# A change to a kernel

A Trainium2 kernel in raw Bass. Each change is traced through the code before it is run; then its result is given, and at the end why.

## The inputs

The reference program's inputs, by name, type and shape:

~~~text
x: float32 [32, 128, 128]
cond_1024: float32 [32, 128]
L0_cond_weight: float32 [128, 128]
L0_attn_W_qkv: float32 [128, 3072]
L0_attn_W_out: float32 [1024, 128]
L0_cond2_W_f: float32 [128, 128]
L0_cond2_b_f: float32 [128]
L0_cond2_W_i: float32 [128, 128]
L0_cond2_b_i: float32 [128]
L0_cond2_W_h: float32 [128, 128]
L0_cond2_b_h: float32 [128]
L0_ffn_cn_w1: float32 [128, 128]
L0_ffn_cn_b1: float32 [128]
L0_ffn_cn_w2: float32 [128, 64]
L0_ffn_cn_b2: float32 [64]
L0_ffn_cn_w3: float32 [64, 32]
L0_ffn_cn_b3: float32 [32]
L0_ffn_cn_w4: float32 [32, 1]
L0_ffn_cn_b4: float32 [1]
L0_ffn_gc_w1: float32 [128, 64]
L0_ffn_gc_b1: float32 [64]
L0_ffn_gc_w2: float32 [64, 32]
L0_ffn_gc_b2: float32 [32]
L0_ffn_gc_w3: float32 [32, 1]
L0_ffn_gc_b3: float32 [1]
L0_ffn_adaptive_range: float32 [1]
L1_cond_gate_w: float32 [384, 4]
L1_cond_gate_b: float32 [4]
L1_cond_time_w: float32 [128, 8]
L1_cond_time_b: float32 [8]
L1_cond_ew1: float32 [4, 128, 512]
L1_cond_eb1: float32 [4, 512]
L1_cond_ew2: float32 [4, 512, 128]
L1_cond_eb2: float32 [4, 128]
L1_cond_sw1: float32 [128, 512]
L1_cond_sb1: float32 [512]
L1_cond_sw2: float32 [512, 128]
L1_cond_sb2: float32 [128]
L1_attn_Wq: float32 [128, 128]
L1_attn_bq: float32 [128]
L1_attn_Wk: float32 [128, 128]
L1_attn_bk: float32 [128]
L1_attn_Wv: float32 [128, 128]
L1_attn_bv: float32 [128]
L1_attn_gamma: float32 [128]
L1_attn_beta: float32 [128]
L1_cond2_base_layer: float32 [128, 128]
L1_cond2_w1: float32 [128, 128]
L1_cond2_b1: float32 [128]
L1_cond2_w2: float32 [128, 2048]
L1_cond2_b2: float32 [2048]
L1_cond2_ln_g: float32 [128]
L1_cond2_ln_b: float32 [128]
L1_ffn_slot_init: float32 [64, 128]
L1_ffn_w1: float32 [256, 64]
L1_ffn_b1: float32 [64]
L1_ffn_w2: float32 [64, 64]
L1_ffn_b2: float32 [64]
L1_ffn_tau: float32 [1]
L1_ffn_Wih: float32 [384, 128]
L1_ffn_Whh: float32 [384, 128]
L1_ffn_bih: float32 [384]
L1_ffn_bhh: float32 [384]
L1_ffn_wq: float32 [128, 32]
L1_ffn_bq: float32 [32]
L1_ffn_wk: float32 [128, 32]
L1_ffn_bk: float32 [32]
L1_ffn_wv: float32 [128, 128]
L1_ffn_bv: float32 [128]
L1_ffn_ln_g: float32 [128]
L1_ffn_ln_b: float32 [128]
L1_ffn_wvp: float32 [128, 128]
L1_ffn_bvp: float32 [128]
L1_ffn_wo: float32 [128, 128]
L1_ffn_bo: float32 [128]
~~~

## The kernel

This version passes the check below. Parts that the changes do not touch are left out, as marked.

~~~python
from contextlib import ExitStack
import math
import numpy as np
import concourse.bass as bass
from concourse import mybir
F32 = mybir.dt.float32
F32R = mybir.dt.float32r
ALU = mybir.AluOpType
ACTF = mybir.ActivationFunctionType
AX = mybir.AxisListType
B, T, D = 32, 128, 128
N = B * T
# ... lines 13 to 38 left out
    def wait_ge(self, sem, value):
        if value > self.met.get(sem.num, 0):
            self.eng.wait_ge(sem, value)
            self.met[sem.num] = value
def build(nc, xT_d, w_d, out_d):
    ctx = ExitStack()
    with ctx:
        def sb(name, shape, dt=F32):
            return ctx.enter_context(nc.sbuf_tensor(name, shape, dt))
        def signal(name):
            return ctx.enter_context(nc.semaphore(name))
        PB = [ctx.enter_context(nc.psum_tensor(f"PB{i}", [128, 512], F32)) for i in range(8)]
        W = sb("W", [128, WIDE - FIRST])
# ... lines 52 to 58 stand in the diff
        def w(name, rows=128, a=0, b=None):
            o, c = OFF[name]
            b = c if b is None else b
            if o < FIRST:
                return W1[0:rows, o + a:o + b]
            return W[0:rows, o - FIRST + a:o - FIRST + b]
        taken = [0]
# ... lines 66 to 72 stand in the diff
            area["AR"] = scope.enter_context(nc.sbuf_tensor(f"AR_{label}", [128, cols], F32))
            area["RR"] = scope.enter_context(nc.sbuf_tensor(f"RR_{label}", [128, rcols], F32R)) if rcols else None
# ... lines 75 to 85 left out
        pe, act, dve, pool, sp = Lane(nc.tensor), Lane(nc.scalar), Lane(nc.vector), Lane(nc.gpsimd), Lane(nc.sync)
        CH = 8
        def cs(tile, c, n=512):
            return tile[:, c * n:(c + 1) * n]
        def v4(ap):
            return ap.rearrange("p (b t) -> p b t", b=4)
        def v8(ap):
            return ap.rearrange("p (b s) -> p b s", b=8)
        def over(ap, axis, shape):
            return ap.unsqueeze(axis).broadcast_to(shape)
        ident = w("ident")
# ... lines 97 to 114 left out
        taken[0] = 0
        c_eps8, c_eps5 = sm(1), sm(1)
        taken[0] = 8
# ... lines 118 to 153 left out
        through, drained = {}, {}
# ... lines 155 to 189 left out
        WEIGHTS = [(h, *x) for h in range(2) for x in (("wq", QWH, QWL, -0.125), ("wk", KWH, KWL, 1.0), ("wv", VWH, VWL, 1.0))]
        def act_weights(i):
            h, name, hi, lo, scale = WEIGHTS[i]
            act.wait_ge(s_wv if name == "wv" else s_wq, 16)
            nc.scalar.activation(cs(hi, h), cs(w(name), h), ACTF.Copy, scale=scale).then_inc(s_wh, 1)
        def dve_weights(i):
            h, name, hi, lo, scale = WEIGHTS[i]
# ... lines 197 to 236 left out
        def pe_v(v):
            c, g = split(v)
            sl = slice(g * 256, (g + 1) * 256)
# ... lines 240 to 313 left out
        def pe_y(j, parts=range(4)):
# ... lines 315 to 602 left out
        sc, tmod, lg, wbc = sm(4), sm(8), sm(4), sm(128)
# ... lines 604 to 613 left out
        s_lop, s_lod, s_dn, s_ty, s_pa = signal("hl_pool"), signal("hl_dve"), signal("down"), signal("down_out"), signal("acc")
# ... lines 615 to 617 left out
        s_qp, s_qt, s_qz = signal("q_mm"), signal("q_relu"), signal("spread_zero")
# ... lines 619 to 623 left out
        def passes3(key, sem, value, side=0):
# ... lines 625 to 719 left out
        def dve_couple(p, y, st, steps=range(4)):
# ... lines 721 to 824 left out
        def tokens(ap, x):
# ... lines 826 to 1144 left out
        def pool_layers():
# ... lines 1146 to 1148 left out
            for t in range(19):
# ... lines 1150 to 1152 left out
                    pool_couple(p, y, st)
                if 4 <= t < 14:
# ... lines 1155 to 1164 stand in the diff
            pool.wait_ge(s_hx, 1)
            for r in range(8):
                nc.gpsimd.tensor_copy(hx4[:, r, :, r:r + 1], hT.unsqueeze(2)).then_inc(s_hx, 1)
        def sp_layers():
            sp.wait_ge(s_qz, 2)
            sp.wait_ge(s_qt, 1)
            sp_spread(RAW[0], QS[0], s_q[0])
            sp.wait_ge(s_kx, 1)
# ... lines 1173 to 1178 left out
        QS = [later.enter_context(nc.sbuf_tensor("QS0", [128, 2048], F32, side="right")), w("ew2")]
        KR = [later.enter_context(nc.sbuf_tensor("KR0", [128, 2048], F32, side="right")), None]
# ... lines 1181 to 1195 left out
        KR[1] = ar(2048)
        XBP = [ar(128) for _ in range(2)]
        ar(4096)
        LN = [ar(512) for _ in range(2)]
# ... lines 1200 to 1209 left out
        bns = [sm(6) for _ in range(2)]
        smean, b1e = sm(1), sm(1)
        isq8 = float(1.0 / np.sqrt(8))
        s_S5, s_mx5, s_sub, s_ex5 = signal("S5"), signal("max5"), signal("less_max5"), signal("exp5")
        s_T5, s_cp5, s_pv5, s_ov = signal("T5"), signal("pt5"), signal("pv5"), signal("vy_zero")
        s_o5, s_oT, s_nd, s_na, s_nb = signal("o5"), signal("o5T"), signal("norm5"), signal("norm5_add"), signal("norm5_stats")
# ... lines 1216 to 1233 stand in the diff
                yield FINISH[i], c
        through5, drained5 = {}, {4: [], 6: []}
        def passes5(key, first, sem, value):
            through5[key] = first, len(drained5[first])
            drained5[first].append((sem, value))
        def plan_aside(what, c):
            if what == "query":
                passes5(("q", c), 4, s_qt, c + 1)
            if what == "key":
                passes5(("ks", c), 6, s_kx, c + 1)
                passes5(("k", c), 4, s_kt, c + 1)
            if what == "tokens":
                passes5(("x", c), 4, s_xc, c + 1)
            if what == "b1":
                passes5("b1", 6, s_b1, 3)
            if what == "factors":
# ... lines 1250 to 1257 stand in the diff
                passes5(("B", c), 6, s_fd, 3 * c + 3)
        def plan_asides(s):
# ... lines 1260 to 1287 left out
        def bank5(key):
            first, n = through5[key]
            return PB[first + n % 2]
        def pe_drained5(key):
            first, n = through5[key]
            if n >= 2:
                pe.wait_ge(*drained5[first][n - 2])
# ... lines 1295 to 1335 left out
        def pe_PV5(q):
            pe.wait_ge(s_ov, q % 3 + 1)
            pe.wait_ge(s_vy, 2 * q + 2)
            pe_drained5(("o", q))
# ... lines 1340 to 1346 left out
        def act_o5(q):
            act.wait_ge(s_oT, q - 1)
            act.wait_ge(s_pv5, q + 1)
            nc.scalar.activation(OT5[q % 2], bank5(("o", q))[:, :], ACTF.Copy).then_inc(s_o5, 1)
        def pe_oT(q):
            pe_drained5(("oT", q))
# ... lines 1353 to 1356 left out
        def dve_norm5(q):
            c, b, n = q // 4, q % 4, 4 * q
            o3 = bank5(("oT", q))[:, :].rearrange("p (h v) -> p h v", h=16)
            r, sl = rc5[q % 2], cs(LN[c % 2], b, 128)
            dve.wait_ge(s_xm, 3 * c + 3)
            dve.wait_ge(s_oT, q + 1)
            nc.vector.tensor_scalar(r.unsqueeze(2), o3[:, :, 8:9], iqm[:, q:q + 1], None, ALU.add).then_inc(s_nd, 1)
            dve.wait_ge(s_nd, n + 1)
# ... lines 1365 to 1371 stand in the diff
            c, b = q // 4, q % 4
            sl = cs(LN[c % 2], b, 128)
            pool.wait_ge(s_xc, c + 1)
            pool.wait_ge(s_nd, 4 * q + 4)
            nc.gpsimd.tensor_tensor(sl, sl, cs(X2[c % 2], b, 128), ALU.add).then_inc(s_na, 1)
        def dve_stats5(q):
            sl = cs(LN[q // 4 % 2], q % 4, 128)
            dve.wait_ge(s_na, q + 1)
            nc.vector.bn_stats(bns[q % 2], sl).then_inc(s_nb, 1)
            dve.wait_ge(s_nb, 2 * q + 1)
            nc.vector.bn_aggr(mv[:, 2 * q:2 * q + 2], bns[q % 2]).then_inc(s_nb, 1)
        def pe_v5(q):
            pe_drained5(("v", q))
            nc.tensor.matmul(bank5(("v", q))[:, 0:128], HF[:, q * 128:(q + 1) * 128], w("av"), start=True, stop=True).then_inc(s_vm, 1)
        def dve_v5(q):
            dve.wait_ge(s_vm, q + 1)
            dve.wait_ge(s_vy, 2 * (q - 2) + 1)
            nc.vector.tensor_tensor(VT[q % 2], bank5(("v", q))[:, 0:128], w("bv"), ALU.add).then_inc(s_vt, 1)
# ... lines 1390 to 1400 left out
        def act_query5(c):
# ... lines 1402 to 1407 left out
        def act_key5(c):
# ... lines 1409 to 1416 left out
        def act_tokens5(c):
# ... lines 1418 to 1435 left out
        def pe_factors(i):
# ... lines 1437 to 1443 left out
            else:
                hh = i - 1
# ... lines 1446 to 1463 left out
        def dve_b1(i):
# ... lines 1465 to 1468 left out
            nc.vector.tensor_tensor(b1e[0:64, :], bank5("b1")[0:64, 0:1], w("fb1", 64), ALU.add).then_inc(s_b1, 1)
        def pool_root5(c):
            q0, n = 4 * c, 5 * c
            pool.wait_ge(s_nb, 2 * (q0 + 3) + 2)
            nc.gpsimd.tensor_scalar(rstd[:, q0:q0 + 4].unsqueeze(2), m3[:, q0:q0 + 4, 1:2], 1e-8, None, ALU.add).then_inc(s_fl, 1)
            nc.gpsimd.tensor_scalar(lmean[:, q0:q0 + 4].unsqueeze(2), m3[:, q0:q0 + 4, 0:1], -1.0, None, ALU.mult).then_inc(s_fl, 1)
            pool.wait_ge(s_fl, n + 1)
            nc.gpsimd.tensor_tensor(rstd[:, q0:q0 + 4], rstd[:, q0:q0 + 4], mhalf, ALU.pow).then_inc(s_fl, 1)
            pool.wait_ge(s_fl, n + 3)
            nc.gpsimd.tensor_tensor(lmean[:, q0:q0 + 4], lmean[:, q0:q0 + 4], rstd[:, q0:q0 + 4], ALU.mult).then_inc(s_fl, 1)
            nc.gpsimd.tensor_tensor(cs(XF, c), cs(XF, c), w("beta").broadcast_to([128, 512]), ALU.add).then_inc(s_fl, 1)
        def act_apply5(c):
            act.wait_ge(s_fl, 5 * c + 4)
            for b in range(4):
                q, sl = 4 * c + b, cs(LN[c % 2], b, 128)
                t = nc.scalar.activation(sl, sl, ACTF.Identity, bias=lmean[:, q:q + 1], scale=rstd[:, q:q + 1])
            t.then_inc(s_ln, 1)
        def pe_gamma5(c):
            pe_drained5(("T", c))
            pe.wait_ge(s_ln, c + 1)
            for b in range(4):
                mm = nc.tensor.transpose(bank5(("T", c))[:, b * 128:(b + 1) * 128], cs(LN[c % 2], b, 128), ident)
# ... lines 1491 to 1516 stand in the diff
            pe_drained5(("B", c))
            nc.tensor.matmul(bank5(("B", c))[:, :], w("base"), cs(XF, c), start=True, stop=False)
            pe.wait_ge(s_facd, 3)
            pe.wait_ge(s_fd, 3 * c + 2)
# ... lines 1521 to 1527 stand in the diff
                if what in table:
                    table[what](c)
# ... lines 1530 to 1532 left out
        MR = [place(14592 + 256 * c, 256) for c in range(8)]
        ATT = place(14592, 2048)
        ALPHA = place(16640, 2048)
        LG = [place(12288 + 256 * c, 256) for c in range(8)]
# ... lines 1537 to 1541 left out
        hn, wvo, bvo = place(22272, 64), place(22336, 128), place(22464, 128)
        gh = place(22592, 128)
# ... lines 1544 to 1549 stand in the diff
        pairs = [slice(p * 128, (p + 1) * 128) for p in range(4)]
# ... lines 1551 to 1557 stand in the diff
        s_ld = [signal(f"slots_dve{n}") for n in range(4)]
        s_ll = [signal(f"slots_pool{n}") for n in range(4)]
        s_gh = [signal(f"slots_hidden{n}") for n in range(4)]
# ... lines 1561 to 1570 stand in the diff
            for r in range(18):
                for what, c in ROUNDS.get(r, [("steps", r)]):
                    if what == "steps":
                        for n in range(4):
                            if 3 <= r - BEGIN[n] + 3 < 17:
                                yield "step", n, r - BEGIN[n] + 3
                    else:
                        yield what, c, 0
        def pe_order():
            yield "setup", 0, 0
            yield "hidden", 0, 0
            yield "hidden", 1, 0
            for c in (2, 3, 4, 5, 6):
                yield "hidden", c, 0
            yield "logits", 0, 0
            yield "logits", 1, 0
            yield "tokens", 0, 0
# ... lines 1588 to 1594 stand in the diff
            yield "logits", 3, 0
            yield "hidden", 7, 0
            yield "logits", 4, 0
            yield from rounds()
# ... lines 1599 to 1605 left out
        def passes7(key, sem, value):
            b = ring7[turn7[0] % len(ring7)]
            turn7[0] += 1
            through7[key], before7[key] = b, last7[b]
            last7[b] = (sem, value)
        def plan_step(n, i):
            la, ld = s_la[n], s_ld[n]
# ... lines 1613 to 1625 left out
            if i == 9:
                for p in range(4):
                    passes7(("sc", n, p), ld, 13 + p)
            if i == 10:
                passes7(("pT", n), la, 11)
                passes7(("sT", n), la, 12)
# ... lines 1632 to 1643 stand in the diff
                    passes7("hn", s_s7d, 11)
                    passes7("vo", s_s7d, 12)
# ... lines 1646 to 1652 stand in the diff
                    passes7(("at", c), s_att, c + 1)
                if what == "add":
# ... lines 1655 to 1658 left out
        def bank7(key):
            return PB[through7[key]]
        def pe_drained7(key):
            pe.wait_ge(*before7[key])
        def pe_hidden(c):
            pe_drained7(("hid", c))
            pe.wait_ge(s_fd, 3 * c + 3)
            nc.tensor.matmul(bank7(("hid", c))[0:64, :], w("fw1a"), cs(HF, c), start=True, stop=True).then_inc(s_hm, 1)
        def act_hidden(c):
# ... lines 1668 to 1670 left out
            nc.scalar.activation(H1s[c][0:64, :], bank7(("hid", c))[0:64, :], ACTF.Gelu, bias=b1e[0:64, :]).then_inc(s_h1g, 1)
        def pe_logits(c):
            pe.wait_ge(s_h1o, 1)
            pe.wait_ge(s_h1g, c + 1)
            pe_drained7(("lg", c))
            for b in range(4):
                mm = nc.tensor.matmul(bank7(("lg", c))[:, b * 64:(b + 1) * 64], H1s[c][0:65, b * 128:(b + 1) * 128], w("fw2", 65), start=True, stop=True)
            mm.then_inc(s_lg, 1)
        def dve_top(c):
            i, lg7 = c % 2, bank7(("lg", c))[:, 0:256]
            dve.wait_ge(s_lg, c + 1)
# ... lines 1682 to 1714 stand in the diff
        def act_turn(c):
            act.wait_ge(s_at, c + 1)
            nc.scalar.activation(ATT[:, c * 256:(c + 1) * 256], bank7(("at", c))[:, 0:256], ACTF.Copy).then_inc(s_att, 1)
# ... lines 1718 to 1722 left out
        def act_tokens(c):
            act.wait_ge(s_pv5, NB5)
            act.wait_ge(s_xt, c + 1)
            nc.scalar.activation(XTM[:, 4 * c:4 * c + 4, 0:128], v4(bank7(("xt", c))[:, :]), ACTF.Copy).then_inc(s_xtm, 1)
        def pe_slots(n, i):
            T2, T3, SN, VV, VS = tiles[n]
            SI, T1 = cs(HF, 2 * n), cs(HF, 2 * n + 1)
            la, ld, lp = s_la[n], s_ld[n], s_lp[n]
# ... lines 1731 to 1737 stand in the diff
                    for p in range(2):
                        for hh in range(2):
                            q = 8 * n + 4 * hf + 2 * p + hh
                            mm = nc.tensor.matmul(out[64 * hh:64 * hh + 64, 129 * p:129 * p + 129], ALPHA[:, q * 64:(q + 1) * 64], XTM[:, q, :],
                                                  start=True, stop=True)
                    mm.then_inc(lp, 1)
            if i == 4:
# ... lines 1745 to 1748 left out
                mm.then_inc(lp, 1)
            if i == 5:
                pe.wait_ge(la, 1)
                for g in range(2):
                    pe_drained7((f"g{g}", n))
                    nc.tensor.matmul(bank7((f"g{g}", n))[:, :], w("wihT", 128, g * 128, (g + 1) * 128), SI, start=True, stop=True).then_inc(lp, 1)
            if i == 6:
                pe_drained7(("gn", n))
                nc.tensor.matmul(bank7(("gn", n))[:, :], w("wihT", 128, 256, 384), SI, start=True, stop=True).then_inc(lp, 1)
            if i == 8:
# ... lines 1759 to 1767 left out
                mm.then_inc(lp, 1)
            if i == 9:
                for p in range(4):
                    pe_drained7(("sc", n, p))
                pe.wait_ge(la, 6)
# ... lines 1773 to 1775 left out
                mm.then_inc(lp, 1)
            if i == 10:
                pe_drained7(("pT", n))
                pe.wait_ge(la, 10)
                for p in range(4):
                    mm = nc.tensor.transpose(bank7(("pT", n))[:, pairs[p]], T3[:, pairs[p]], ident)
                mm.then_inc(lp, 1)
# ... lines 1783 to 1785 left out
                mm.then_inc(lp, 1)
            if i == 11:
                pe_drained7(("pv", n))
                pe.wait_ge(ld, 12)
                pe.wait_ge(la, 11)
                for p in range(4):
                    mm = nc.tensor.matmul(bank7(("pv", n))[:, pairs[p]], SI[:, pairs[p]], VV[:, pairs[p]], start=True, stop=True)
# ... lines 1793 to 1806 stand in the diff
            if i >= 15:
                c = 2 * n + i - 15
# ... lines 1809 to 1821 stand in the diff
            SI, T1 = cs(HF, 2 * n), cs(HF, 2 * n + 1)
            la, ld, lp = s_la[n], s_ld[n], s_lp[n]
            dn7, mx7, sm7, rs7, bn7, mv7 = stats[n]
            if i == 4:
                act.wait_ge(lp, 3)
                nc.scalar.activation(SI, bank7(("siT", n))[:, :], ACTF.Copy).then_inc(la, 1)
            if i == 5:
                act.wait_ge(s_s7d, 8)
                act.wait_ge(s_gh[n], 1)
                nc.scalar.activation(T1, T1, ACTF.Tanh, bias=br, scale=0.5).then_inc(la, 1)
                act.wait_ge(s_gh[n], 2)
                nc.scalar.activation(T2, T2, ACTF.Tanh, bias=bz, scale=0.5).then_inc(la, 1)
            if i == 6:
                act.wait_ge(ld, 8)
                nc.scalar.activation(T3, T1, ACTF.Tanh, bias=bih[:, 2:3]).then_inc(la, 1)
            if i == 8:
                act.wait_ge(s_s7d, 9)
                act.wait_ge(ld, 11)
                act.wait_ge(lp, 8)
                nc.scalar.activation(T1[:, 0:128], bank7(("qk", n))[:, 0:128], ACTF.Identity, bias=nq, scale=-sc7).then_inc(la, 1)
                nc.scalar.activation(T2[:, 0:128], bank7(("qk", n))[:, 128:256], ACTF.Identity, bias=w("fbk")).then_inc(la, 1)
            if i == 9:
                for p in range(4):
                    act.wait_ge(ld, 13 + p)
                    nc.scalar.activation(T3[:, pairs[p]], T3[:, pairs[p]], ACTF.Exp, bias=mx7[:, p:p + 1], scale=-1.0,
                                         accum_out=sm7[:, p:p + 1]).then_inc(la, 1)
            if i == 10:
                act.wait_ge(lp, 11)
# ... lines 1850 to 1858 stand in the diff
            la, ld, lp = s_la[n], s_ld[n], s_lp[n]
            dn7, mx7, sm7, rs7, bn7, mv7 = stats[n]
            if i == 3:
                for hf in range(2):
                    b3 = bank7(("si", n, hf))[:, 0:258].rearrange("p (q d) -> p q d", d=129)
                    d2 = dn7[:, 2 * hf:2 * hf + 2]
                    dve.wait_ge(lp, 1 + hf)
                    nc.vector.tensor_scalar(d2.unsqueeze(2), b3[:, :, 128:129], 1e-8, None, ALU.add).then_inc(ld, 1)
                    dve.wait_ge(ld, 3 * hf + 1)
                    nc.vector.reciprocal(d2, d2).then_inc(ld, 1)
                    dve.wait_ge(ld, 3 * hf + 2)
                    nc.vector.tensor_tensor(T2[:, 256 * hf:256 * hf + 256].rearrange("p (q d) -> p q d", d=128), b3[:, :, 0:128],
                                            over(d2, 2, [128, 2, 128]), ALU.mult).then_inc(ld, 1)
            if i == 5:
                dve.wait_ge(s_s7d, 11)
                dve.wait_ge(lp, 4)
                nc.vector.tensor_tensor(v8(T1), v8(bank7(("g0", n))[:, :]), over(gh[:, 0:64], 1, [128, 8, 64]), ALU.add).then_inc(s_gh[n], 1)
                dve.wait_ge(lp, 5)
                nc.vector.tensor_tensor(v8(T2), v8(bank7(("g1", n))[:, :]), over(gh[:, 64:128], 1, [128, 8, 64]), ALU.add).then_inc(s_gh[n], 1)
            if i == 6:
                dve.wait_ge(s_s7d, 10)
                dve.wait_ge(la, 2)
                nc.vector.scalar_tensor_tensor(v8(T1), v8(T1), 1.0, over(hn, 1, [128, 8, 64]), ALU.add, ALU.mult).then_inc(ld, 1)
                dve.wait_ge(lp, 6)
                dve.wait_ge(ld, 7)
                nc.vector.tensor_tensor(T1, T1, bank7(("gn", n))[:, :], ALU.add).then_inc(ld, 1)
            if i == 7:
# ... lines 1886 to 1888 left out
                nc.vector.scalar_tensor_tensor(SN, T2, 1.0, SN, ALU.add, ALU.mult).then_inc(ld, 1)
                dve.wait_ge(ld, 10)
                nc.vector.scalar_tensor_tensor(SN, SN, 0.5, T3, ALU.mult, ALU.add).then_inc(ld, 1)
            if i == 8:
                dve.wait_ge(lp, 9)
                nc.vector.tensor_tensor(v4(VV), v4(bank7(("v", n))[:, :]), over(w("fbv"), 1, [128, 4, 128]), ALU.add).then_inc(ld, 1)
            if i == 9:
                dve.wait_ge(lp, 10)
# ... lines 1897 to 1899 left out
            if i == 10:
                dve.wait_ge(la, 10)
                nc.vector.reciprocal(sm7, sm7).then_inc(ld, 1)
            if i == 11:
                dve.wait_ge(la, 12)
                dve.wait_ge(lp, 13)
                dve.wait_ge(ld, 17)
                for p in range(4):
                    nc.vector.scalar_tensor_tensor(T1[:, pairs[p]], bank7(("pv", n))[:, pairs[p]], sm7[:, p:p + 1], T1[:, pairs[p]],
                                                   ALU.mult, ALU.add).then_inc(ld, 1)
                for p in range(4):
                    dve.wait_ge(ld, 18 + p)
                    nc.vector.bn_stats(bn7[:, 6 * p:6 * p + 6], T1[:, pairs[p]]).then_inc(ld, 1)
# ... lines 1913 to 1942 stand in the diff
                mm = nc.tensor.matmul(bank7("hn")[:, at:at + 64], w("whhT", 128, g * 128, (g + 1) * 128), w("slotT"), start=True, stop=True)
            mm.then_inc(s_s7m, 1)
            pe_drained7("vo")
            nc.tensor.matmul(bank7("vo")[:, 0:128], w("wvpT"), w("wo"), start=True, stop=True)
            nc.tensor.matmul(bank7("vo")[:, 128:256], w("bvp").broadcast_to([128, 128]), w("wo"), start=True, stop=True).then_inc(s_s7m, 1)
        def dve_setup():
            nc.vector.tensor_scalar(tinv, w("tau"), -1.0, None, ALU.mult).then_inc(s_s7d, 1)
            dve.wait_ge(s_s7d, 1)
            nc.vector.tensor_tensor(tinv, tinv, w("tau"), ALU.max).then_inc(s_s7d, 1)
            dve.wait_ge(s_s7d, 2)
            nc.vector.tensor_scalar(tinv, tinv, 0.1, None, ALU.add).then_inc(s_s7d, 1)
            dve.wait_ge(s_s7d, 3)
            nc.vector.reciprocal(tinv, tinv).then_inc(s_s7d, 1)
            for k, (dst, g) in enumerate(((br, 0), (bz, 1))):
                nc.vector.tensor_tensor(dst, bih[:, g:g + 1], bhh[:, g:g + 1], ALU.add).then_inc(s_s7d, 1)
                dve.wait_ge(s_s7d, 5 + 2 * k)
                nc.vector.tensor_scalar(dst, dst, 0.5, None, ALU.mult).then_inc(s_s7d, 1)
            nc.vector.tensor_scalar(nq, w("fbq"), -sc7, None, ALU.mult).then_inc(s_s7d, 1)
            dve.wait_ge(s_s7m, 1)
            nc.vector.tensor_scalar(hn, bank7("hn")[:, 0:64], bhh[:, 2:3], 0.5, ALU.add, ALU.mult).then_inc(s_s7d, 1)
# ... lines 1963 to 1969 stand in the diff
            pe_down(NJ - 1, 3)
            pe.wait_ge(s_qt, 1)
            pe.wait_ge(s_kt, 1)
            pe.wait_ge(s_kx, 1)
# ... lines 1974 to 1980 stand in the diff
                if q == NB5:
                    pe_setup()
                    pe_hidden(0)
# ... lines 1984 to 1989 stand in the diff
                if q >= 2:
                    pe_PV5(q - 2)
                if q:
                    pe_T5(4 * q - 3)
                step_of(beside, 4 * q)
# ... lines 1995 to 2012 left out
            pe_logits(1)
            pe_tokens(0)
# ... lines 2015 to 2021 stand in the diff
            pe_logits(3)
            pe_hidden(7)
            pe_logits(4)
            parts = {"logits": pe_logits, "tokens": pe_tokens, "turn": pe_turn}
            for what, c, i in rounds():
                if what == "step":
                    pe_slots(c, i)
                elif what in parts:
                    parts[what](c)
        def act_attend2():
# ... lines 2032 to 2038 stand in the diff
                    nc.scalar.activation(wvo, bank7("vo")[:, 0:128], ACTF.Copy).then_inc(s_s7a, 1)
                if q:
# ... lines 2041 to 2062 left out
                act_hidden(c)
            act_apply5(7)
            act_tokens(0)
# ... lines 2066 to 2076 stand in the diff
                elif what in parts:
                    parts[what](c)
        def dve_attend2():
# ... lines 2080 to 2086 left out
            beside = {"keysum": dve_keysum5, "masks": dve_masks5, "factors": dve_factors, "b1": dve_b1,
# ... lines 2088 to 2121 left out
            parts = {"top": dve_top, "alpha": dve_alpha}
# ... lines 2123 to 2127 left out
        def pool_attend2():
# ... lines 2129 to 2154 left out
            pool_norm5(NB5 - 2)
            pool_norm5(NB5 - 1)
# ... lines 2157 to 2165 stand in the diff
        def sp_attend2():
            sp.wait_ge(s_dn, 4 * NJ)
# ... lines 2168 to 2174 stand in the diff
        act_attend2()
        dve_attend2()
# ... lines 2177 to 2209 left out
    both = np.zeros((128, 64), f)
# ... lines 2211 to 2213 left out
    both = np.zeros((64, 256), f)
# ... lines 2215 to 2307 left out
~~~

## The check

Each version is built for the chip and then run in the instruction-level simulator with its race detector on. The run must end, and the outputs must be finite and agree with the reference within bounds. A version can fail by a data race, a semaphore race, a deadlock, NaN or inf, wrong values, a read of memory that it has not written, or a refusal by the build. The simulator fills memory that was never written with NaN and refuses most reads of bytes that still belong to an earlier tile.

## Change 1, to the kernel above

~~~diff
--- before.py
+++ after.py
@@ -52,7 +52,7 @@
         XF = sb("XF", [128, N])
         HF = sb("HF", [128, N])
         XT = sb("XT", [128, N])
-        small = sb("small", [128, 1600])
+        small = sb("small", [128, 1624])
         scope = ExitStack()
         ctx.callback(scope.close)
         W1 = scope.enter_context(nc.sbuf_tensor("W1", [128, FIRST], F32))
@@ -66,7 +66,7 @@
         def sm(cols):
             a = taken[0]
             taken[0] += cols
-            assert taken[0] <= 1600
+            assert taken[0] <= 1624
             return small[:, a:a + cols]
         area = {}
         def scratch(label, cols, rcols=0):
@@ -1155,10 +1155,10 @@
                     pool_split(t - 4)
             for i in range(7):
                 pool_gating(i)
-            pool.wait_ge(s_dn, 4 * 10)
-            nc.gpsimd.memset(QS[0][:, :], 0.0).then_inc(s_qz, 1)
-            nc.gpsimd.memset(KR[0][:, :], 0.0).then_inc(s_qz, 1)
-            nc.gpsimd.memset(QS[1], 0.0).then_inc(s_qz, 1)
+            for job, tile in ((10, QS[0][:, :]), (13, KR[0][:, :]), (16, QS[1])):
+                pool.wait_ge(s_dn, 4 * job)
+                nc.gpsimd.memset(tile, 0.0).then_inc(s_qz, 1)
+            pool.wait_ge(s_dn, 4 * 19)
             pool.wait_ge(s_cu, 24)
             nc.gpsimd.memset(HX, 0.0).then_inc(s_hx, 1)
             pool.wait_ge(s_hid, 1)
@@ -1216,18 +1216,18 @@
         s_vm, s_vt, s_vy, s_xT, s_xc, s_xm = signal("v5"), signal("v5_bias"), signal("vy"), signal("x2T"), signal("x2_rows"), signal("masks")
         s_ln = signal("ln_applied")
         s_fac, s_facd = signal("factor_mm"), signal("factors")
-        s_fp, s_fd, s_fl, s_x3 = signal("finish_mm"), signal("finish_dve"), signal("finish_pool"), signal("x3")
+        s_fp, s_fd, s_fl = signal("finish_mm"), signal("finish_dve"), signal("finish_pool")
         s_b1, s_b1m, s_hm, s_h1g, s_h1o = signal("b1_dve"), signal("b1_mm"), signal("hid_mm"), signal("hid"), signal("hid_ones")
         LATE = 28
         PROJECT = {4: "query", 6: "key", 7: "keysum", 11: "tokens", 13: "masks"}
-        FINISH = {0: "root", 1: "apply", 4: "gamma", 6: "x3T", 7: "select", 8: "add"}
+        FINISH = {0: "root", 1: "apply", 4: "gamma", 7: "select", 8: "add"}
         def aside(s):
             c, i = divmod(s, 16)
             if c < 7 and i in PROJECT:
                 yield PROJECT[i], c + 1
             if s in (9, 13, 14):
                 yield "factors", (9, 13, 14).index(s)
-            if s == 5:
+            if s == 26:
                 yield "b1", 0
             c, i = divmod(s - LATE, 16)
             if 0 <= c < 7 and i in FINISH:
@@ -1250,8 +1250,6 @@
                 passes5(("f", c), 6, s_facd, c + 1)
             if what == "gamma":
                 passes5(("T", c), 6, s_fd, 3 * c + 1)
-            if what == "x3T":
-                passes5(("T2", c), 4, s_x3, c + 1)
             if what == "select":
                 passes5(("A", c), 6, s_fd, 3 * c + 2)
             if what == "add":
@@ -1365,7 +1363,7 @@
             nc.vector.reciprocal(r, r).then_inc(s_nd, 1)
             dve.wait_ge(s_nd, n + 2)
             nc.vector.tensor_scalar(r, r, qm[:, q:q + 1], None, ALU.mult).then_inc(s_nd, 1)
-            dve.wait_ge(s_fp, 4 * (c - 2) + 1)
+            dve.wait_ge(s_fp, 3 * (c - 2) + 1)
             dve.wait_ge(s_nd, n + 3)
             nc.vector.tensor_tensor(sl.rearrange("p (h v) -> p h v", h=16), o3[:, :, 0:8], over(r, 2, [128, 16, 8]), ALU.mult).then_inc(s_nd, 1)
         def pool_norm5(q):
@@ -1491,26 +1489,18 @@
             mm.then_inc(s_fp, 1)
         def dve_gamma5(c):
             dve.wait_ge(s_fl, 5 * c + 5)
-            dve.wait_ge(s_fp, 4 * c + 1)
+            dve.wait_ge(s_fp, 3 * c + 1)
             nc.vector.scalar_tensor_tensor(cs(XF, c), bank5(("T", c))[:, :], w("gamma"), cs(XF, c), ALU.mult, ALU.add).then_inc(s_fd, 1)
-        def pe_x3T(c):
-            pe_drained5(("T2", c))
-            pe.wait_ge(s_fd, 3 * c + 1)
-            for b in range(4):
-                mm = nc.tensor.transpose(bank5(("T2", c))[:, b * 128:(b + 1) * 128], XF[:, (4 * c + b) * 128:(4 * c + b + 1) * 128], ident)
-            mm.then_inc(s_fp, 1)
-        def act_x3T(c):
-            act.wait_ge(s_fp, 4 * c + 2)
-            nc.scalar.activation(cs(XT, c), bank5(("T2", c))[:, :], ACTF.Copy).then_inc(s_x3, 1)
         def pe_select5(c):
             hh = c // 4
             pe.wait_ge(s_facd, 1)
             pe_drained5(("A", c))
+            pe.wait_ge(s_fd, 3 * c + 1)
             nc.tensor.matmul(bank5(("A", c))[:, :], XA[:, 16 * hh:16 * hh + 16, :].rearrange("p b r -> p (b r)"), cs(XF, c),
                              start=True, stop=True).then_inc(s_fp, 1)
         def dve_select5(c):
-            dve.wait_ge(s_fp, 4 * (c - 2) + 4)
-            dve.wait_ge(s_fp, 4 * c + 3)
+            dve.wait_ge(s_fp, 3 * (c - 2) + 3)
+            dve.wait_ge(s_fp, 3 * c + 2)
             nc.vector.tensor_tensor(v4(GG[c % 2]), v4(bank5(("A", c))[:, :]), over(w("bm16", 128, 4 * (c % 4), 4 * (c % 4) + 4), 2, [128, 4, 128]),
                                     ALU.mult).then_inc(s_fd, 1)
         def pe_add5(c):
@@ -1521,7 +1511,7 @@
             nc.tensor.matmul(bank5(("B", c))[:, :], XBP[c // 4], GG[c % 2], start=False, stop=True).then_inc(s_fp, 1)
         def dve_add5(c):
             dve.wait_ge(s_vm, 4 * c + 4)
-            dve.wait_ge(s_fp, 4 * c + 4)
+            dve.wait_ge(s_fp, 3 * c + 3)
             nc.vector.tensor_tensor(cs(HF, c), cs(XF, c), bank5(("B", c))[:, :], ALU.add).then_inc(s_fd, 1)
         def step_of(table, s):
             for what, c in aside(s):
@@ -1544,6 +1534,7 @@
         tinv, br, bz, nq = sm(1), sm(1), sm(1), sm(1)
         m8 = [sm(32) for _ in range(2)]
         sums = [sm(4) for _ in range(2)]
+        nmax = [sm(4) for _ in range(2)]
         stats = [(sm(4), sm(4), sm(4), sm(4), sm(24), sm(8)) for _ in range(4)]
         bih, bhh = w("bih"), w("bhh")
         sc7 = float(32.0 ** -0.5)
@@ -1551,7 +1542,7 @@
         slot8 = over(w("slotT"), 1, [128, 8, 64])
         s_s7p, s_s7d, s_s7m, s_s7a = signal("slot_pool"), signal("slot_setup"), signal("slot_mm"), signal("slot_act")
         s_lg, s_xt, s_at = signal("logits"), signal("tokensT"), signal("alphaT")
-        s_xtm, s_rex, s_att = signal("tokens"), signal("route_exp"), signal("att")
+        s_xtm, s_rex, s_ral, s_att = signal("tokens"), signal("route_exp"), signal("alpha"), signal("att")
         s_r0, s_r1 = signal("route_top"), signal("route_alpha")
         s_lp = [signal(f"slots_mm{n}") for n in range(4)]
         s_la = [signal(f"slots_act{n}") for n in range(4)]
@@ -1561,10 +1552,10 @@
         def b4(ap):
             return ap.rearrange("p (b s) -> p b s", b=4)
         BEGIN = [0, 1, 3, 4]
-        ROUNDS = {0: [("tokens", 3), ("top", 3), ("steps", 0), ("logits", 5), ("alpha", 2), ("alpha", 3), ("tokens", 4), ("top", 4)],
-                  1: [("logits", 6), ("turn", 0), ("turn", 1), ("steps", 1), ("tokens", 5), ("top", 5), ("logits", 7), ("alpha", 4)],
-                  2: [("turn", 2), ("turn", 3), ("tokens", 6), ("top", 6), ("alpha", 5), ("steps", 2), ("tokens", 7), ("top", 7)],
-                  3: [("alpha", 6), ("turn", 4), ("turn", 5), ("steps", 3), ("alpha", 7)],
+        ROUNDS = {0: [("top", 3), ("tokens", 3), ("logits", 5), ("steps", 0), ("alpha", 2), ("alpha", 3), ("top", 4), ("tokens", 4)],
+                  1: [("logits", 6), ("top", 5), ("turn", 0), ("turn", 1), ("steps", 1), ("tokens", 5), ("top", 6), ("logits", 7), ("alpha", 4)],
+                  2: [("top", 7), ("turn", 2), ("turn", 3), ("alpha", 5), ("tokens", 6), ("steps", 2), ("alpha", 6), ("tokens", 7)],
+                  3: [("alpha", 7), ("turn", 4), ("turn", 5), ("steps", 3)],
                   4: [("turn", 6), ("steps", 4)],
                   5: [("turn", 7), ("steps", 5)]}
         def rounds():
@@ -1588,7 +1579,6 @@
             yield "gamma", 7, 0
             yield "tokens", 1, 0
             yield "logits", 2, 0
-            yield "x3T", 7, 0
             yield "select", 7, 0
             yield "tokens", 2, 0
             yield "add", 7, 0
@@ -1632,12 +1622,12 @@
             if i == 11:
                 passes7(("pv", n), ld, 21)
             if i == 13:
-                passes7(("yT", n), la, 13)
+                passes7(("yT", n), la, 14)
             if i == 14:
-                passes7(("vs", n), ld, 34)
+                passes7(("vs", n), ld, 30)
             if i >= 15:
-                passes7(("o", n, i, 0), ld, 35 + 2 * (i - 15))
-                passes7(("o", n, i, 1), ld, 36 + 2 * (i - 15))
+                passes7(("o", n, i, 0), la, 15 + 2 * (i - 15))
+                passes7(("o", n, i, 1), la, 16 + 2 * (i - 15))
         def plan7():
             for what, c, i in pe_order():
                 if what == "setup":
@@ -1646,7 +1636,7 @@
                 if what == "hidden":
                     passes7(("hid", c), s_h1g, c + 1)
                 if what == "logits":
-                    passes7(("lg", c), s_r0, 4 * c + 4)
+                    passes7(("lg", c), s_rex, 2 * c + 2)
                 if what == "tokens":
                     passes7(("xt", c), s_xtm, c + 1)
                 if what == "turn":
@@ -1682,33 +1672,39 @@
             for b in range(4):
                 t = nc.vector.max(m8[i][:, 8 * b:8 * b + 8], lg7[:, b * 64:(b + 1) * 64])
             t.then_inc(s_r0, 1)
-            dve.wait_ge(s_r0, 4 * c + 1)
-            nc.vector.tensor_tensor(b4(LG[c]), b4(lg7), b4(m8[i])[:, :, 0:1].broadcast_to([128, 4, 64]), ALU.subtract).then_inc(s_r0, 1)
+            dve.wait_ge(s_rex, 2 * (c - 2) + 2)
+            dve.wait_ge(s_r0, 3 * c + 1)
+            nc.vector.tensor_scalar(nmax[i].unsqueeze(2), b4(m8[i])[:, :, 0:1], tinv, -1.0, ALU.mult, ALU.mult).then_inc(s_r0, 1)
             for b in range(4):
                 sl = slice(b * 64, (b + 1) * 64)
-                t = nc.vector.match_replace(out=MR[c][:, sl], in_to_replace=m8[i][:, 8 * b:8 * b + 8], in_values=lg7[:, sl], imm_value=-3.0e38)
+                t = nc.vector.match_replace(out=MR[c][:, sl], in_to_replace=m8[i][:, 8 * b:8 * b + 8], in_values=lg7[:, sl], imm_value=-1.0e37)
             t.then_inc(s_r0, 1)
-            dve.wait_ge(s_r0, 4 * c + 3)
-            nc.vector.tensor_tensor(MR[c], MR[c], lg7, ALU.not_equal).then_inc(s_r0, 1)
         def act_top(c):
-            act.wait_ge(s_s7d, 4)
-            act.wait_ge(s_r0, 4 * c + 2)
-            nc.scalar.activation(LG[c], LG[c], ACTF.Exp, scale=tinv).then_inc(s_rex, 1)
+            lg7 = bank7(("lg", c))[:, 0:256]
+            for k, (dst, src) in enumerate(((LG[c], lg7), (MR[c], MR[c]))):
+                act.wait_ge(s_r0, 3 * c + 3)
+                for b in range(4):
+                    sl = slice(b * 64, (b + 1) * 64)
+                    t = nc.scalar.activation(dst[:, sl], src[:, sl], ACTF.Exp, bias=nmax[c % 2][:, b:b + 1], scale=tinv)
+                t.then_inc(s_rex, 1)
         def dve_alpha(c):
             i, al = c % 2, ALPHA[:, c * 256:(c + 1) * 256]
-            dve.wait_ge(s_r0, 4 * c + 4)
-            dve.wait_ge(s_rex, c + 1)
+            dve.wait_ge(s_ral, c - 1)
+            dve.wait_ge(s_rex, 2 * c + 2)
+            nc.vector.tensor_tensor(al, LG[c], MR[c], ALU.subtract).then_inc(s_r1, 1)
+            dve.wait_ge(s_r1, 3 * c + 1)
+            nc.vector.tensor_reduce(sums[i], b4(al), AX.X, ALU.add).then_inc(s_r1, 1)
+            dve.wait_ge(s_r1, 3 * c + 2)
+            nc.vector.reciprocal(sums[i], sums[i]).then_inc(s_r1, 1)
+        def act_alpha(c):
+            act.wait_ge(s_r1, 3 * c + 3)
             for b in range(4):
-                sl = slice(b * 64, (b + 1) * 64)
-                t = nc.vector.tensor_tensor_reduce(al[:, sl], LG[c][:, sl], MR[c][:, sl], 1.0, 0.0, ALU.mult, ALU.add, sums[i][:, b:b + 1])
-            t.then_inc(s_r1, 1)
-            dve.wait_ge(s_r1, 3 * c + 1)
-            nc.vector.reciprocal(sums[i], sums[i]).then_inc(s_r1, 1)
-            dve.wait_ge(s_r1, 3 * c + 2)
-            nc.vector.tensor_tensor(b4(al), b4(al), over(sums[i], 2, [128, 4, 64]), ALU.mult).then_inc(s_r1, 1)
+                sl = ALPHA[:, c * 256 + b * 64:c * 256 + (b + 1) * 64]
+                t = nc.scalar.activation(sl, sl, ACTF.Copy, scale=sums[c % 2][:, b:b + 1])
+            t.then_inc(s_ral, 1)
         def pe_turn(c):
             pe_drained7(("at", c))
-            pe.wait_ge(s_r1, 3 * c + 3)
+            pe.wait_ge(s_ral, c + 1)
             for p in range(2):
                 mm = nc.tensor.transpose(bank7(("at", c))[:, p * 128:(p + 1) * 128], ALPHA[:, c * 256 + p * 128:c * 256 + (p + 1) * 128], ident)
             mm.then_inc(s_at, 1)
@@ -1731,7 +1727,7 @@
             if i == 3:
                 pe.wait_ge(s_xtm, 2 * n + 2)
                 pe.wait_ge(s_s7p, 1)
-                pe.wait_ge(s_r1, 3 * (2 * n + 1) + 3)
+                pe.wait_ge(s_ral, 2 * n + 2)
                 for hf in range(2):
                     out = bank7(("si", n, hf))
                     pe_drained7(("si", n, hf))
@@ -1793,14 +1789,14 @@
                 mm.then_inc(lp, 1)
             if i == 13:
                 pe_drained7(("yT", n))
-                pe.wait_ge(ld, 33)
+                pe.wait_ge(la, 13)
                 for p in range(4):
                     mm = nc.tensor.transpose(bank7(("yT", n))[:, pairs[p]], T1[:, pairs[p]], ident)
                 mm.then_inc(lp, 1)
             if i == 14:
                 pe_drained7(("vs", n))
                 pe.wait_ge(s_s7a, 1)
-                pe.wait_ge(la, 13)
+                pe.wait_ge(la, 14)
                 for p in range(4):
                     mm = nc.tensor.matmul(bank7(("vs", n))[:, pairs[p]], T2[:, pairs[p]], wvo, start=True, stop=True)
                 mm.then_inc(lp, 1)
@@ -1809,13 +1805,17 @@
                 outs = [bank7(("o", n, i, hh)) for hh in range(2)]
                 pe_drained7(("o", n, i, 0))
                 pe_drained7(("o", n, i, 1))
-                pe.wait_ge(s_att, c + 1)
-                pe.wait_ge(ld, 34)
                 for p in range(2):
+                    m = 2 * c + p
                     for hh in range(2):
-                        m = 2 * c + p
+                        q = 2 * m + hh
+                        nc.tensor.matmul(outs[hh][:, p * 128:(p + 1) * 128], XF[:, q * 128:(q + 1) * 128], ident, start=True, stop=False)
+                    if p == 0:
+                        pe.wait_ge(s_att, c + 1)
+                        pe.wait_ge(ld, 30)
+                    for hh in range(2):
                         mm = nc.tensor.matmul(outs[hh][:, p * 128:(p + 1) * 128], ATT[64 * hh:64 * hh + 64, m * 128:(m + 1) * 128],
-                                              VS[64 * hh:64 * hh + 64, pairs[m % 4]], start=True, stop=True)
+                                              VS[64 * hh:64 * hh + 64, pairs[m % 4]], start=False, stop=True)
                 mm.then_inc(lp, 1)
         def act_slots(n, i):
             T2, T3, SN, VV, VS = tiles[n]
@@ -1850,9 +1850,21 @@
                 nc.scalar.activation(SI, bank7(("pT", n))[:, :], ACTF.Copy).then_inc(la, 1)
                 act.wait_ge(lp, 12)
                 nc.scalar.activation(T1, bank7(("sT", n))[:, :], ACTF.Copy).then_inc(la, 1)
+            if i == 12:
+                act.wait_ge(ld, 21)
+                act.wait_ge(s_ll[n], 4)
+                for p in range(4):
+                    t = nc.scalar.activation(T1[:, pairs[p]], T1[:, pairs[p]], ACTF.Identity, bias=dn7[:, p:p + 1], scale=rs7[:, p:p + 1])
+                t.then_inc(la, 1)
             if i == 13:
                 act.wait_ge(lp, 14)
                 nc.scalar.activation(T2, bank7(("yT", n))[:, :], ACTF.Identity, bias=w("flnb"), scale=w("flng")).then_inc(la, 1)
+            if i >= 15:
+                c = 2 * n + i - 15
+                x4 = cs(XT, c).rearrange("p (q hh t) -> p q hh t", q=2, hh=2)
+                act.wait_ge(lp, 16 + i - 15)
+                for hh in range(2):
+                    nc.scalar.activation(x4[:, :, hh, :], bank7(("o", n, i, hh))[:, 0:256].rearrange("p (q t) -> p q t", q=2), ACTF.Copy).then_inc(la, 1)
         def dve_slots(n, i):
             T2, T3, SN, VV, VS = tiles[n]
             SI, T1 = cs(HF, 2 * n), cs(HF, 2 * n + 1)
@@ -1913,30 +1925,21 @@
                 for p in range(4):
                     dve.wait_ge(ld, 22 + p)
                     nc.vector.bn_aggr(mv7[:, 2 * p:2 * p + 2], bn7[:, 6 * p:6 * p + 6]).then_inc(ld, 1)
-            if i == 12:
-                dve.wait_ge(s_ll[n], 2)
-                for p in range(4):
-                    nc.vector.tensor_scalar(T1[:, pairs[p]], T1[:, pairs[p]], mv7[:, 2 * p:2 * p + 1], rs7[:, p:p + 1],
-                                            ALU.subtract, ALU.mult).then_inc(ld, 1)
             if i == 14:
                 dve.wait_ge(s_s7d, 12)
                 dve.wait_ge(lp, 15)
                 nc.vector.tensor_tensor(v4(VS), v4(bank7(("vs", n))[:, :]), over(bvo, 1, [128, 4, 128]), ALU.add).then_inc(ld, 1)
-            if i >= 15:
-                c = 2 * n + i - 15
-                x4 = cs(XT, c).rearrange("p (q hh t) -> p q hh t", q=2, hh=2)
-                dve.wait_ge(s_s7p, c + 2)
-                dve.wait_ge(lp, 16 + i - 15)
-                for hh in range(2):
-                    nc.vector.tensor_tensor(x4[:, :, hh, :], x4[:, :, hh, :], bank7(("o", n, i, hh))[:, 0:256].rearrange("p (q t) -> p q t", q=2),
-                                            ALU.add).then_inc(ld, 1)
         def pool_slots(n, i):
             dn7, mx7, sm7, rs7, bn7, mv7 = stats[n]
             if i == 11:
                 pool.wait_ge(s_ld[n], 29)
-                nc.gpsimd.tensor_scalar(rs7.unsqueeze(2), mv7.rearrange("p (q s) -> p q s", s=2)[:, :, 1:2], 1e-5, None, ALU.add).then_inc(s_ll[n], 1)
+                m7 = mv7.rearrange("p (q s) -> p q s", s=2)
+                nc.gpsimd.tensor_scalar(rs7.unsqueeze(2), m7[:, :, 1:2], 1e-5, None, ALU.add).then_inc(s_ll[n], 1)
+                nc.gpsimd.tensor_scalar(dn7.unsqueeze(2), m7[:, :, 0:1], -1.0, None, ALU.mult).then_inc(s_ll[n], 1)
                 pool.wait_ge(s_ll[n], 1)
                 nc.gpsimd.tensor_tensor(rs7, rs7, mhalf, ALU.pow).then_inc(s_ll[n], 1)
+                pool.wait_ge(s_ll[n], 3)
+                nc.gpsimd.tensor_tensor(dn7, dn7, rs7, ALU.mult).then_inc(s_ll[n], 1)
         def pe_setup():
             pe_drained7("hn")
             for at, g in ((0, 2), (64, 0), (128, 1)):
@@ -1963,7 +1966,7 @@
             nc.vector.tensor_copy(gh, bank7("hn")[:, 64:192]).then_inc(s_s7d, 1)
             dve.wait_ge(s_s7m, 2)
             dve.wait_ge(s_s7a, 1)
-            nc.vector.tensor_copy(bvo, bank7("vo")[:, 128:256]).then_inc(s_s7d, 1)
+            nc.vector.tensor_tensor(bvo, bank7("vo")[:, 128:256], w("bo"), ALU.add).then_inc(s_s7d, 1)
         def pe_attend2():
             pe.wait_ge(s_ge, 4 * NJ)
             pe_S5(0)
@@ -1974,7 +1977,7 @@
             pe_tokens5(0)
             pe_v5(0)
             beside = {"query": pe_query5, "key": pe_key5, "tokens": pe_tokens5, "factors": pe_factors, "b1": pe_b1,
-                      "gamma": pe_gamma5, "x3T": pe_x3T, "select": pe_select5, "add": pe_add5}
+                      "gamma": pe_gamma5, "select": pe_select5, "add": pe_add5}
             for q in range(NB5 + 1):
                 if 0 < q < NB5:
                     pe_S5(q)
@@ -1984,6 +1987,7 @@
                     pe_hidden(1)
                 if q == 1:
                     pe.wait_ge(s_ty, NJ)
+                if q == 4:
                     pe.wait_ge(s_pa, added(NJ - 1))
                 if q:
                     pe_T5(4 * q - 4)
@@ -2015,7 +2019,6 @@
             pe_gamma5(7)
             pe_tokens(1)
             pe_logits(2)
-            pe_x3T(7)
             pe_select5(7)
             pe_tokens(2)
             pe_add5(7)
@@ -2032,7 +2035,7 @@
             act.wait_ge(s_dn, 4 * NJ)
             act.wait_ge(s_kd[0], spreads(0))
             act_tokens5(0)
-            beside = {"query": act_query5, "key": act_key5, "tokens": act_tokens5, "apply": act_apply5, "x3T": act_x3T}
+            beside = {"query": act_query5, "key": act_key5, "tokens": act_tokens5, "apply": act_apply5}
             for q in range(NB5 + 1):
                 if q == NB5:
                     act.wait_ge(s_s7m, 2)
@@ -2066,11 +2069,12 @@
             act_top(0)
             act_top(1)
             act_tokens(1)
-            act_x3T(7)
             act_top(2)
             act_tokens(2)
             act_hidden(7)
-            parts = {"top": act_top, "tokens": act_tokens, "turn": act_turn}
+            act_alpha(0)
+            act_alpha(1)
+            parts = {"top": act_top, "alpha": act_alpha, "tokens": act_tokens, "turn": act_turn}
             for what, c, i in rounds():
                 if what == "step":
                     act_slots(c, i)
@@ -2157,9 +2161,6 @@
             pool_root5(7)
             pool.wait_ge(s_pv5, NB5)
             nc.gpsimd.memset(XTM[:, :, 128:129], 1.0).then_inc(s_s7p, 1)
-            for c in range(CH):
-                pool.wait_ge(s_x3, c + 1)
-                nc.gpsimd.tensor_tensor(v4(cs(XT, c)), v4(cs(XT, c)), over(w("bo"), 1, [128, 4, 128]), ALU.add).then_inc(s_s7p, 1)
             for what, c, i in rounds():
                 if what == "step":
                     pool_slots(c, i)
@@ -2168,7 +2169,7 @@
             for c in range(1, CH):
                 sp_project(c)
             for c in range(CH):
-                sp.wait_ge(s_ld[c // 2], 36 + 2 * (c % 2))
+                sp.wait_ge(s_la[c // 2], 16 + 2 * (c % 2))
                 nc.sync.dma_start(out_d[4 * c:4 * c + 4, :, :].rearrange("b t d -> t b d"), v4(cs(XT, c))).then_inc(s_out, 16)
             sp.wait_ge(s_out, 16 * CH)
         pe_attend2()
~~~

### Trace

1. Hunks in order.
 - `small` and the `sm` limit: 1600 to 1624 columns.
 - `pool_layers`: memsets of QS[0], KR[0], QS[1], HX behind `s_dn` 40, 52, 64, 76.
 - Signals and tables: `s_x3` and `x3T` leave; `b1` moves from s=5 to s=26.
 - `s_fp` goes from four to three increments per chunk (gamma, select, add).
 - `nmax` and `s_ral` are new; ROUNDS is reordered.
 - Routing: two exponentials and a subtraction; normalising moves to ScalarE.
 - Slots: the normalisation at i=12 and the output copies at i>=15 move to ScalarE. `XF` is transposed in PSUM and accumulated. `bo` moves into `bvo`.
 - The `s_pa` wait moves from q==1 to q==4. SP waits on `s_la`.

2. Space. `nmax` takes 2*4 = 8 columns and the limit grows by 24 (96 bytes per partition). One signal goes and one comes. Small growth.

3. `s_fp` by hand. For c=0: gamma 1, select 2, add 3. For c=3: 10, 11, 12. For c=7: 22, 23, 24. `dve_gamma5` waits 3c+1, `dve_select5` 3c+2, `dve_add5` 3c+3. GG[c%2] reuse waits 3(c-2)+3, the add of c-2. LN reuse waits 3(c-2)+1, the gamma of c-2. Did deleting `pe_x3T` remove the wait that ordered PE's read of XF after gamma? The new `pe.wait_ge(s_fd, 3 * c + 1)` in `pe_select5` supplies it.

4. `dve_top(c)`. `s_r0` rises to 3c+1 (max), 3c+2 (nmax), 3c+3 (match_replace). Could nmax[i] be overwritten while chunk c-2 uses it? `dve.wait_ge(s_rex, 2 * (c - 2) + 2)` covers both exponentials of c-2; for c=2 it is 2, for c=7 it is 12. ScalarE reads the logits bank only after 3c+3, so VectorE is out of the bank. Its release, `s_rex` 2c+2, follows both engines' reads. ScalarE's dropped `s_s7d` 4 wait concerns `tinv`. `dve_setup` waits `s_s7d` 5, which covers the reciprocal, and `s_r0` carries that on if setup precedes top; that placement is left out.

5. Values. `tinv` = 1/(|tau|+0.1) is at most 10, so -1.0e37 scales to at least -1e38, finite, and Exp gives 0. An unselected element passes through the same scale, bias and function in LG and MR, so the difference is exactly 0. Selected ones keep exp(l-max). The maximum contributes about 1, so the sum cannot be zero.

6. `dve_alpha` / `act_alpha`. `sums[i]` is reused after `s_ral` c-1, meaning `act_alpha(c-2)`. `s_r1` is 3c+1, 3c+2, 3c+3, and ScalarE waits the third. ATT[c] shares bytes with MR[c] at 14592+256c. MR's last read passes through `s_r1`, `s_ral`, `s_at` before `act_turn` writes, so that overlay closes. The Copy with a [128,1] scale is a new form; the ScalarE description allows pointer scales, though the builder's own rule for Copy is unseen.

7. Does the ring now deadlock, since a logits bank frees only at ScalarE's `act_top`? The ring length is unprinted. In the passing order, at most 7 banks would make a PSUM request before or within round 1's slot step wait for `top 5`, which VectorE placed after that step; so 8 banks is the workable reading. New sequence: lg3 15, hid7 16, lg4 17, xt3 18, lg5 19, si00 20, si01 21, xt4 22, lg6 23, at0 24, at1 25, siT0 26, si10 27, si11 28, xt5 29, lg7 30, at2 31.
 - lg6 follows lg3: `act_top(3)`, first in round 0.
 - at1 follows lg4: `act_top(4)`, round 0.
 - si10 follows lg5: `act_top(5)`, now ahead of `turn` and steps in round 1 for both engines.
 - at2 follows lg6: `act_top(6)`, late round 1; PE reaches at2 in round 2.
 - at4 (38) follows lg7: `act_top(7)`, first in round 2.
 No cycle appears.

8. Waits on `s_ral`. Step i=3 needs 2, 4, 6, 8 at rounds 0, 1, 3, 4. Alphas 0 and 1 precede the rounds, 2 and 3 fall in round 0, 5 in round 2, 7 in round 3. Turn 4 needs 5 (round 1). All are produced earlier.

9. Slot counters. `la`: i=4 1; i=5 3; i=6 4; i=8 6; i=9 10; i=10 12; i=12 13; i=13 14; i=15 15,16; i=16 17,18. PE waits 13 and 14, plans release at 14, 15/16 and 17/18, SP waits 16 and 18. `ld`: 29 after aggregation, 30 for VS; `pe.wait_ge(ld, 30)` matches.

10. ScalarE overwrites T1 at i=12 after only `ld` 21; are `bn_stats` reads at 22 to 25 still pending? `s_ll[n]` 4 comes from the pool after `s_ld[n]` 29, so they are finished. The pool's -mean (2), pow (3) and product behind `pool.wait_ge(s_ll[n], 3)` give dn7 = -mean*rstd, the right bias. dn7's previous use is at i=3, finished.

11. Output accumulation. XF.T @ ident with start=True, then ATT/VS with start=False in the same 128 columns. For p=1, start=True clears the bank's written bits per the Trainium skill (PSUM page), but p=0 has finished and its data stay. The two `hh` use separate banks. Each alpha row sums to 1, so `bo` inside VS contributes `bo` once. The `s_att` and `ld` waits at p=0 precede both p.

12. XF must now survive to i=16. The printed `place` calls do not name its storage and the tiles' placement is left out; no printed write touches XF after gamma. XT's ScalarE writes follow `lp`, hence PE's earlier reads.

13. Moved waits. Each pool memset waits at least as long as before. Could `s_dn` 76 block? It needs 19 jobs before `pe_down(NJ - 1, 3)`; NJ is unprinted. The `s_pa` wait now comes after q=4's `pe_S5` and before the rest of q=4's work, and `b1`, at s=26, stays after it. `factors` at s=9 may run before it; its operands are left out, so no fault can be shown.

14. Forecast. Counters, values and bank cycle all close. The riskiest new access is ScalarE's in-place T1 write at i=12, closed by `act.wait_ge(s_ll[n], 4)`. Residual doubt lies in XF's lifetime, the later `s_pa` wait and Copy's pointer scale. A pass is expected.

Verdict before the run: it passes the check (chance of passing: 75 in 100).

### Result

The version passed the check. It also gave the right result on a Trainium2 chip.

## Why change 1 passed

A near version failed with a data race:

~~~text
PsumBankConflict: PSUM bank conflict (core 0): Activation READ(PB1) and the earlier DVE READ(PB1) both use PSUM bank 1, partitions 0-31, and nothing orders them: the earlier instruction is DVE instruction #3427 and engine Activation is only synchronized with DVE instructions through #3423.
Prior Instruction I-16523 : DVE MatchReplace out=[dt.float32@AR_s5_set+14784:[[22720, 128], [1, 64]]] in=[dt.float32@small_set+1346:[[1624, 128], [1, 8]], dt.float32@PB1_set+192:[[512, 128], [1, 64]]] imm_value=-1e+37  update:S[route_top]++1
[cut]
~~~

From that version to this one (the hunks that bear on the fault; 2 others are left out):

~~~diff
--- before.py
+++ after.py
@@ -1683,5 +1683,5 @@
             lg7 = bank7(("lg", c))[:, 0:256]
             for k, (dst, src) in enumerate(((LG[c], lg7), (MR[c], MR[c]))):
-                act.wait_ge(s_r0, 3 * c + 2 + k)
+                act.wait_ge(s_r0, 3 * c + 3)
                 for b in range(4):
                     sl = slice(b * 64, (b + 1) * 64)
~~~

The easiest place to break is the logits bank, which VectorE and ScalarE both read. `dve_top(c)` signals `s_r0` at 3c+1 for the maxima, 3c+2 for `nmax`, and 3c+3 only on the last of four `match_replace` reads of `lg7`. `act_top(c)` also reads `lg7`, and its `act.wait_ge(s_r0, 3 * c + 3)` puts that read after all four.

The near version waited for `3 * c + 2 + k`. At k=0 that is the `nmax` count, so the exponentials could start beside `match_replace`. The message fits chunk 0, b=3: output column 14784 is 14592+192, and the read is at PB1+192. Instruction #3427 is the fourth `match_replace`. #3423, the last one synchronized, is four earlier, where `nmax` stands.

The message sets the deciding rule: two engines may not both read one bank and partition group unless something orders them. The Trainium skill's PSUM page agrees and reports read against read colliding on trn2, with error 1004 and wrong data.

The release side holds as well. The next user of the bank waits for `s_rex` at 2c+2, which follows both engines' reads. The kernel before the change had no such overlap, because VectorE copied the shifted logits to `LG[c]` and ScalarE read only SBUF.

The trace in hindsight. The forecast was right. Step 4 decided it: "ScalarE reads the logits bank only after 3c+3, so VectorE is out of the bank". The recount agrees, although the last step named the `T1` write as riskiest. Step 7's eight-bank ring is an inference, since the length and the lines under `add` are left out. Step 13 (`s_dn` 76, `factors` before the `s_pa` wait), step 12 (XF storage), step 4's placement of setup and step 8's VectorE alphas 0 and 1 also rested on unprinted lines. The pass settles these for the checked run, with the Copy's pointer scale in step 6. The correct chip result supports them on trn2.

To carry over. When an operand read moves from an SBUF copy to the PSUM bank itself, check that the second engine waits for the last read of that bank by the first, not merely for the value it needs.
